# A change to a kernel

A Trainium2 kernel in raw Bass for eight cores. Each change is traced through the code before it is run; then its result is given, and at the end why.

## The inputs

From the reference program:

~~~python
kernel_name = 'mk_seq_preln_d1_jaxref_1024_64b1ea'
def setup_inputs(seed: int = 0):
    np.random.seed(seed)
    _w = jnp.asarray
    def _L0_attn_setup():
        import jax, jax.numpy as jnp
        import numpy as np
        N_IN = 1024
        KSIZE = 31
        PAD_L = 30
        HEADS = 16
        key = jax.random.key(seed)
        k1, k2 = jax.random.split(key)
        B, T, C = (2, 2048, N_IN)
        x = jax.random.normal(k1, (B, T, C), dtype=jnp.float32)
        w_lin = jax.random.normal(k2, (HEADS * KSIZE, C), dtype=jnp.float32) * (1.0 / np.sqrt(C))
        return {'x': x, 'w_lin': w_lin}
    _L0_attn_in = _L0_attn_setup()
    def _L0_ffn_setup():
        import jax, jax.numpy as jnp
        import numpy as np
        THRESH_FACTOR = 0.7
        def ternary_quantize(w):
            delta = THRESH_FACTOR * jnp.mean(jnp.abs(w))
            return jnp.where(w > delta, 1.0, jnp.where(w < -delta, -1.0, 0.0)).astype(w.dtype)
        key = jax.random.key(seed)
        k1, k2, k3 = jax.random.split(key, 3)
        B, S, D_IN, D_OUT = (8, 4096, 1024, 1024)
        inp = {'input': jax.random.normal(k1, (B, S, D_IN), dtype=jnp.float32), 'weight': jax.random.normal(k2, (D_OUT, D_IN), dtype=jnp.float32) * (1.0 / np.sqrt(D_IN)), 'alpha': jnp.ones((1,), dtype=jnp.float32), 'bias': jax.random.normal(k3, (D_OUT,), dtype=jnp.float32) * (1.0 / np.sqrt(D_IN))}
        return inp
    _L0_ffn_in = _L0_ffn_setup()
    _d = {
        "L0_attn_x": _L0_attn_in["x"],
        "L0_attn_w_lin": _L0_attn_in["w_lin"],
        "L0_ffn_weight": _L0_ffn_in["weight"],
        "L0_ffn_alpha": _L0_ffn_in["alpha"],
        "L0_ffn_bias": _L0_ffn_in["bias"],
    }
    _x0 = _d["L0_attn_x"]
    _d["L0_attn_x"] = jax.random.normal(jax.random.fold_in(jax.random.key(seed), 1), (4, 4096, 1024), dtype=_x0.dtype)
    del _x0
    return _d
~~~

## The kernel

This version passes the check below.

~~~python
import contextlib
import numpy as np
import concourse.bass as bass
import concourse.mybir as mybir
from concourse.bass_utils import run_bass_kernel_spmd
F32 = mybir.dt.float32
BF16 = mybir.dt.bfloat16
ALU = mybir.AluOpType
ACT = mybir.ActivationFunctionType
AX = mybir.AxisListType
NCORES = 8
T = 2048
C = 1024
H = 16
K = 31
R = 64
F = H * K
NT = T // 128
NC8 = C // 128
EPS = 1e-5
BROW = 128 * H
SROW = BROW + H
BOFF = 34 * H
BREAD = 32 * H
NSTG = 2
LT = 1
LN = 2
LS = 3
LB = 3
LX = LB + 1
LA = LX + 1
LF = 7
NI = NT + LF
NX1 = 7
NBN = 3
NXT2 = LF - LX
NSM = 4
EPITCH = H
def build_nc():
    nc = bass.Bass("TRN2", target_bir_lowering=False)
    x_d = nc.dram_tensor("x", [T, C], F32, kind="ExternalInput")
    halo_d = nc.dram_tensor("halo", [32, C], F32, kind="ExternalInput")
    wl_d = nc.dram_tensor("wl", [128, NC8 * F], F32, kind="ExternalInput")
    wt_d = nc.dram_tensor("wt", [128, NC8 * C], F32, kind="ExternalInput")
    bias_d = nc.dram_tensor("bias", [1, C], F32, kind="ExternalInput")
    alpha_d = nc.dram_tensor("alpha", [1, 1], F32, kind="ExternalInput")
    out_d = nc.dram_tensor("out", [T, C], F32, kind="ExternalOutput")
    stage_d = nc.dram_tensor("stage", [NSTG * 128 * SROW + BOFF], BF16, kind="Internal")
    al = nc.alloc_sbuf_tensor
    xs = al("xs", [128, NT * C], F32)
    wtern_at = (nc.sbuf_base + 31) // 32 * 32
    wtern = al("wtern", [128, NC8 * C], BF16)
    wlf = nc.alloc_sbuf_tensor_at("wlf", [128, NC8 * F], F32, offset=wtern_at)
    wlb = al("wlb", [128, NC8 * F], BF16)
    biasb = al("biasb", [128, C], F32)
    xh = al("xh", [64, C], F32)
    ident = al("ident", [128, 128], BF16)
    xn = al("xn", [128, NX1 * C], BF16)
    xhs = al("xhs", [128, NX1 * C], BF16)
    xnT = al("xnT", [128, 2 * C], BF16)
    lg = al("lg", [128, 2 * F], F32)
    ex = al("ex", [128, 2 * K * EPITCH], F32)
    wn = al("wn", [128, 2 * F], BF16)
    zero = al("zero", [128, SROW - F], BF16)
    wtf = al("wtf", [128, NC8 * C], F32)
    bn = al("bn", [128, NBN * BROW], BF16)
    bts = al("bts", [128, 2 * BROW], BF16)
    xn2 = al("xn2", [128, 2 * C], BF16)
    xn2T = al("xn2T", [128, NXT2 * C], BF16)
    onesf = al("onesf", [128, 128], F32)
    alphab = al("alphab", [128, 1], F32)
    nalpha = al("nalpha", [128, 1], F32)
    mhalf = al("mhalf", [128, 1], F32)
    st1 = al("st1", [128, (NT + 1) * 12], F32)
    st2 = al("st2", [128, NT * 12], F32)
    mv1 = al("mv1", [128, (NT + 1) * 2], F32)
    mv2 = al("mv2", [128, NT * 2], F32)
    ve1 = al("ve1", [128, NT + 1], F32)
    rs1 = al("rs1", [128, NT + 1], F32)
    nm1 = al("nm1", [128, NT + 1], F32)
    ve2 = al("ve2", [128, NT], F32)
    rp2 = al("rp2", [128, NT], F32)
    rs2 = al("rs2", [128, NT], F32)
    nm2 = al("nm2", [128, NT], F32)
    mx = al("mx", [128, NSM * H], F32)
    sums = al("sums", [128, NSM * H], F32)
    recs = al("recs", [128, NSM * H], F32)
    absp = al("absp", [128, 16], F32)
    dlt = al("dlt", [128, 2], F32)
    ps_t1 = nc.alloc_psum_tensor("ps_t1", [128, C], BF16)
    ps_t2 = nc.alloc_psum_tensor("ps_t2", [128, C], BF16)
    ps_wp = nc.alloc_psum_tensor("ps_wp", [128, 512], F32)
    ps_bt = nc.alloc_psum_tensor("ps_bt", [128, 1024], BF16)
    ps_pa = nc.alloc_psum_tensor("ps_pa", [128, C], F32)
    ps_ff = [nc.alloc_psum_tensor(f"ps_ff{i}", [128, 512], F32) for i in range(2)]
    stack = contextlib.ExitStack()
    def sem(name):
        return stack.enter_context(nc.semaphore(name))
    s_x = [sem(f"xl{i}") for i in range(NT)]
    s_halo = sem("halo")
    s_wl = [sem(f"wl{i}") for i in range(4)]
    s_wt = [sem(f"wt{i}") for i in range(4)]
    s_ba_ld = sem("bald")
    s_al_ld = sem("alld")
    s_prep = sem("prep")
    s_st = sem("st")
    s_mv1 = sem("mv1")
    s_ln1 = sem("ln1")
    s_n1h = sem("n1h")
    s_n1 = sem("n1")
    s_cast = sem("cast")
    s_casta = sem("casta")
    s_hs = [sem(f"hs{i}") for i in range(NX1)]
    s_t1 = sem("t1")
    s_te1 = sem("te1")
    s_wp = sem("wp")
    s_mx = sem("mx")
    s_sub = sem("sub")
    s_ex = sem("ex")
    s_sum = sem("sum")
    s_rec = sem("rec")
    s_mu = sem("mu")
    s_sw = [sem(f"sw{i}") for i in range(4)]
    s_rd = [sem(f"rd{i}") for i in range(NBN)]
    s_bt = sem("bt")
    s_ge = sem("ge")
    s_ag = sem("ag")
    s_x1 = sem("x1")
    s_st2 = sem("st2")
    s_mv2 = sem("mv2")
    s_ln2 = sem("ln2")
    s_n2 = sem("n2")
    s_ba = sem("ba")
    s_t2 = sem("t2")
    s_te2 = sem("te2")
    s_ff = sem("ff")
    s_out = sem("out")
    s_od = [sem(f"od{i}") for i in range(4)]
    s_absa = sem("absa")
    s_absv = sem("absv")
    s_abst = sem("abst")
    s_tot = sem("tot")
    s_dlt = sem("dlt")
    s_sg = sem("sg")
    s_tern = sem("tern")
    s_zd = sem("zd")
    s_zb = sem("zb")
    block = stack.enter_context(nc.Block())
    def xs_t(i, lo=0, n=C):
        return xs[:, i * C + lo:i * C + lo + n]
    def slot(t, i, n, size):
        s = i % n
        return t[:, s * size:(s + 1) * size]
    def hs_count(i):
        s, use = i % NX1, i // NX1
        return 32 * (use + 1) - (16 if s == 0 else 0)
    @block.sync
    def _(sync):
        sync.dma_start(xh[32:64, :], halo_d[:]).then_inc(s_halo, 16)
        def load_x(i):
            sync.dma_start(xs_t(i), x_d[i * 128:(i + 1) * 128, :]).then_inc(s_x[i], 16)
        load_x(0)
        load_x(1)
        for q in range(4):
            sync.dma_start(wlf[:, 2 * q * F:2 * (q + 1) * F],
                           wl_d[:, 2 * q * F:2 * (q + 1) * F]).then_inc(s_wl[q], 16)
        sync.dma_start(alphab[:], bass.AP(alpha_d, 0, [[0, 128], [1, 1]])).then_inc(s_al_ld, 16)
        load_x(2)
        def half_shift(i):
            sync.wait_ge(s_n1, i + 1)
            if i >= NX1:
                sync.wait_ge(s_ag, i - NX1 + 1)
            sync.dma_start(xhs[64:128, (i % NX1) * C:(i % NX1 + 1) * C],
                           xn[0:64, (i % NX1) * C:(i % NX1 + 1) * C]).then_inc(s_hs[i % NX1], 16)
            if i + 1 < NT:
                j = (i + 1) % NX1
                if i + 1 >= NX1:
                    sync.wait_ge(s_ag, i + 1 - NX1 + 1)
                sync.dma_start(xhs[0:64, j * C:(j + 1) * C],
                               xn[64:128, (i % NX1) * C:(i % NX1 + 1) * C]).then_inc(s_hs[j], 16)
        def stage_write(i):
            sync.wait_ge(s_mu, i + 1)
            if i == 0:
                sync.wait_ge(s_zd, 32)
            if i >= NSTG:
                j = i - NSTG
                sync.wait_ge(s_rd[j % NBN], 32 * (j // NBN + 1))
            sync.dma_start(bass.AP(stage_d, (i % NSTG) * 128 * SROW + BOFF, [[SROW, 128], [1, F]]),
                           wn[:, (i % 2) * F:(i % 2 + 1) * F]).then_inc(s_sw[i % 4], 16)
        def stage_read(i):
            sync.wait_ge(s_sw[i % 4], 16 * (i // 4 + 1))
            if i >= NBN:
                sync.wait_ge(s_bt, 2 * (i - NBN) + 2)
            o = (i % NBN) * BROW
            for hf in range(2):
                sync.dma_start(bn[64 * hf:64 * hf + 64, o + BREAD:o + BROW],
                               bass.AP(stage_d, ((i % NSTG) * 128 + hf * 64) * SROW + BREAD,
                                       [[BROW, 64], [1, BROW - BREAD]])).then_inc(s_rd[i % NBN], 16)
        def store(i):
            sync.wait_ge(s_out, 2 * i + 2)
            sync.dma_start(out_d[i * 128:(i + 1) * 128, :], xs_t(i)).then_inc(s_od[i % 4], 16)
        sync.wait_ge(s_zb, 1)
        sync.dma_start(bass.AP(stage_d, BOFF + F, [[NSTG * SROW, 128], [SROW, NSTG], [1, SROW - F]]),
                       bass.AP(zero, 0, [[SROW - F, 128], [0, NSTG], [1, SROW - F]])).then_inc(s_zd, 16)
        sync.dma_start(bass.AP(stage_d, 0, [[BOFF, 1], [1, BOFF]]), zero[0:1, 0:BOFF]).then_inc(s_zd, 16)
        half_shift(0)
        half_shift(1)
        for n in range(NI):
            if n <= LF:
                if n + LN < NT:
                    half_shift(n + LN)
                if 0 <= n - 1 < NT:
                    stage_write(n - 1)
                if 0 <= n - 2 < NT:
                    stage_read(n - 2)
            else:
                if 0 <= n - 2 < NT:
                    stage_read(n - 2)
                if n + LN < NT:
                    half_shift(n + LN)
                if 0 <= n - 1 < NT:
                    stage_write(n - 1)
            if n >= 3 and n + 5 < NT:
                load_x(n + 5)
            if n == 4:
                sync.dma_start(biasb[:], bass.AP(bias_d, 0, [[0, 128], [1, C]])).then_inc(s_ba_ld, 16)
            if 0 <= n - LF < NT:
                store(n - LF)
        for q in range(4):
            sync.wait_ge(s_od[q], 16 * (NT // 4))
    @block.gpsimd
    def _(gpsimd):
        gpsimd.memset(zero[:], 0.0)
        gpsimd.drain().then_inc(s_zb, 1)
        gpsimd.memset(ident[:], 1.0)
        gpsimd.memset(mhalf[:], -0.5)
        gpsimd.memset(onesf[:], 1.0)
        gpsimd.drain()
        gpsimd.affine_select(ident[:], ident[:], [[-1, 128]], ALU.is_equal, 0.0, base=0,
                             channel_multiplier=1)
        gpsimd.memset(xhs[0:32, 0:C], 0.0)
        gpsimd.drain().then_inc(s_prep, 1)
        def ln1(k):
            p = slice(32, 64) if k == 0 else slice(0, 128)
            gpsimd.wait_ge(s_mv1, k + 1)
            gpsimd.tensor_scalar(ve1[p, k:k + 1], mv1[p, 2 * k + 1:2 * k + 2], EPS, None, ALU.add)
            gpsimd.drain()
            gpsimd.tensor_tensor(rs1[p, k:k + 1], ve1[p, k:k + 1], mhalf[p, :], ALU.pow)
            gpsimd.drain()
            gpsimd.tensor_scalar(nm1[p, k:k + 1], mv1[p, 2 * k:2 * k + 1], rs1[p, k:k + 1], -1.0,
                                 ALU.mult, ALU.mult).then_inc(s_ln1, 1)
        def ln2(i):
            gpsimd.wait_ge(s_mv2, i + 1)
            gpsimd.tensor_scalar(ve2[:, i:i + 1], mv2[:, 2 * i + 1:2 * i + 2], EPS, None, ALU.add)
            gpsimd.drain()
            gpsimd.tensor_tensor(rp2[:, i:i + 1], ve2[:, i:i + 1], mhalf[:], ALU.pow)
            gpsimd.drain()
            gpsimd.tensor_scalar(rs2[:, i:i + 1], rp2[:, i:i + 1], alphab[:, 0:1], None, ALU.mult)
            gpsimd.tensor_scalar(nm2[:, i:i + 1], mv2[:, 2 * i:2 * i + 1], rp2[:, i:i + 1],
                                 nalpha[:, 0:1], ALU.mult, ALU.mult).then_inc(s_ln2, 1)
        def weights_mul(i):
            gpsimd.wait_ge(s_rec, i + 1)
            if i >= 2:
                gpsimd.wait_ge(s_sw[(i - 2) % 4], 16 * ((i - 2) // 4 + 1))
            o, e = (i % 2) * F, (i % 2) * K * EPITCH
            gpsimd.tensor_tensor(
                bass.AP(wn, o, [[2 * F, 128], [H, K], [1, H]]),
                bass.AP(ex, e, [[2 * K * EPITCH, 128], [EPITCH, K], [1, H]]),
                bass.AP(recs, (i % NSM) * H, [[NSM * H, 128], [0, K], [1, H]]),
                ALU.mult).then_inc(s_mu, 1)
        def bias_add(i):
            gpsimd.wait_ge(s_n2, i + 1)
            if i == 0:
                gpsimd.wait_ge(s_ba_ld, 16)
            gpsimd.tensor_tensor(xs_t(i), xs_t(i), biasb[:], ALU.add).then_inc(s_ba, 1)
        ln1(0)
        gpsimd.drain()
        ln1(1)
        ln1(2)
        for b in range(NBN):
            gpsimd.memset(bn[:, b * BROW:b * BROW + BREAD], 0.0)
        gpsimd.drain().then_inc(s_zb, 1)
        gpsimd.wait_ge(s_al_ld, 16)
        gpsimd.tensor_scalar(nalpha[:], alphab[:], -1.0, None, ALU.mult)
        gpsimd.drain()
        ln1(3)
        for n in range(NI):
            if 0 <= n - LA < NT:
                bias_add(n - LA)
            if 0 <= n - LX < NT:
                ln2(n - LX)
            if 0 <= n - 1 < NT:
                weights_mul(n - 1)
            if n + LS < NT:
                ln1(n + LS + 1)
        gpsimd.wait_ge(s_out, 2 * NT)
    @block.vector
    def _(vector):
        def stats1_in(k):
            if k == 0:
                return slice(32, 64), xh[32:64, 0:512], xh[32:64, 512:C]
            return slice(0, 128), xs_t(k - 1, 0, 512), xs_t(k - 1, 512, 512)
        def stats1_a(k):
            if k == 0:
                vector.wait_ge(s_halo, 16)
            else:
                vector.wait_ge(s_x[k - 1], 16)
            p, a, _ = stats1_in(k)
            vector.bn_stats(st1[p, 12 * k:12 * k + 6], a)
        def stats1_b(k):
            p, _, b = stats1_in(k)
            vector.bn_stats(st1[p, 12 * k + 6:12 * k + 12], b).then_inc(s_st, 1)
        def aggr1(k):
            p = stats1_in(k)[0]
            vector.wait_ge(s_st, k + 1)
            vector.bn_aggr(mv1[p, 2 * k:2 * k + 2], st1[p, 12 * k:12 * k + 12]).then_inc(s_mv1, 1)
        def residual(i):
            vector.wait_ge(s_ag, i + 1)
            vector.tensor_tensor(xs_t(i), ps_pa[:], xs_t(i), ALU.add).then_inc(s_x1, 1)
        def stats2(i):
            vector.wait_ge(s_x1, i + 1)
            vector.bn_stats(st2[:, 12 * i:12 * i + 6], xs_t(i, 0, 512))
            vector.bn_stats(st2[:, 12 * i + 6:12 * i + 12], xs_t(i, 512, 512)).then_inc(s_st2, 1)
        def aggr2(i):
            vector.wait_ge(s_st2, i + 1)
            vector.bn_aggr(mv2[:, 2 * i:2 * i + 2], st2[:, 12 * i:12 * i + 12]).then_inc(s_mv2, 1)
        def row_max(i):
            vector.wait_ge(s_wp, i + 1)
            vector.tensor_reduce(mx[:, (i % NSM) * H:(i % NSM + 1) * H].unsqueeze(2),
                                 bass.AP(ps_wp, 0, [[512, 128], [1, H], [H, K]]), AX.X, ALU.max,
                                 opt_input=False, opt_output=False).then_inc(s_mx, 1)
        def less_max(i):
            vector.wait_ge(s_mx, i + 1)
            if i >= 2:
                vector.wait_ge(s_ex, i - 1)
            vector.tensor_tensor(bass.AP(lg, (i % 2) * F, [[2 * F, 128], [H, K], [1, H]]),
                                 bass.AP(ps_wp, 0, [[512, 128], [H, K], [1, H]]),
                                 bass.AP(mx, (i % NSM) * H, [[NSM * H, 128], [0, K], [1, H]]),
                                 ALU.subtract).then_inc(s_sub, 1)
        def row_sums(i):
            vector.wait_ge(s_ex, i + 1)
            e = (i % 2) * K * EPITCH
            vector.tensor_reduce(sums[:, (i % NSM) * H:(i % NSM + 1) * H].unsqueeze(2),
                                 bass.AP(ex, e, [[2 * K * EPITCH, 128], [1, H], [EPITCH, K]]), AX.X, ALU.add,
                                 opt_input=False, opt_output=False).then_inc(s_sum, 1)
        def reciprocals(i):
            vector.wait_ge(s_sum, i + 1)
            vector.reciprocal(recs[:, (i % NSM) * H:(i % NSM + 1) * H], sums[:, (i % NSM) * H:(i % NSM + 1) * H]).then_inc(s_rec, 1)
        def out_half(i, hf):
            vector.wait_ge(s_ff, 2 * i + hf + 1)
            vector.wait_ge(s_ba, i + 1)
            vector.tensor_tensor(xs_t(i, 512 * hf, 512), ps_ff[hf][:], xs_t(i, 512 * hf, 512),
                                 ALU.add).then_inc(s_out, 1)
        for k in range(3):
            stats1_a(k)
            stats1_b(k)
            aggr1(k)
        for q in range(0, NC8, 2):
            vector.wait_ge(s_wl[q // 2], 16)
            vector.tensor_copy(wlb[:, q * F:(q + 1) * F], wlf[:, q * F:(q + 1) * F]).then_inc(s_cast, 1)
        stats1_a(3)
        stats1_b(3)
        aggr1(3)
        for n in range(NI):
            if 0 <= n - LX < NT:
                residual(n - LX)
            if 0 <= n - 1 < NT:
                row_sums(n - 1)
            if 0 <= n - LX < NT:
                stats2(n - LX)
            if 0 <= n - 1 < NT:
                reciprocals(n - 1)
            if 0 <= n - LX < NT:
                aggr2(n - LX)
            if n < NT:
                row_max(n)
            if n >= LX and n + LS < NT:
                stats1_a(n + LS + 1)
            if n < NT:
                less_max(n)
            if 0 <= n - LF < NT:
                out_half(n - LF, 0)
            if n < LX:
                stats1_a(n + LS + 1)
            if n + LS < NT:
                stats1_b(n + LS + 1)
            if 0 <= n - LF < NT:
                out_half(n - LF, 1)
            if n + LS < NT:
                aggr1(n + LS + 1)
            if 1 <= n <= 4:
                q = 2 * (n - 1)
                vector.wait_ge(s_wt[q // 2], 16)
                vector.tensor_reduce(absp[:, q:q + 1].unsqueeze(2), wtf[:, q * C:(q + 1) * C].unsqueeze(1),
                                     AX.X, ALU.add, apply_absolute_value=True).then_inc(s_absv, 1)
            if n == 4:
                vector.wait_ge(s_absv, 4)
                vector.wait_ge(s_absa, 4)
                vector.tensor_reduce(absp[:, 8:9].unsqueeze(2), absp[:, 0:8].unsqueeze(1), AX.X,
                                     ALU.add).then_inc(s_abst, 1)
                vector.wait_ge(s_tot, 1)
                vector.tensor_scalar(dlt[:, 0:1], ps_ff[0][:, 0:1], 0.7 / (C * C), None, ALU.mult).then_inc(s_dlt, 1)
            if n in (5, 6):
                for q in range(4 * (n - 5), 4 * (n - 5) + 4):
                    vector.wait_ge(s_sg, q + 1)
                    wt_q = wtern[:, q * C:(q + 1) * C]
                    vector.scalar_tensor_tensor(wt_q, wtf[:, q * C:(q + 1) * C], dlt[:, 0:1], wt_q,
                                                ALU.is_gt, ALU.min).then_inc(s_tern, 1)
    @block.scalar
    def _(scalar):
        def load_wt(q):
            scalar.dma_start(wtf[:, 2 * q * C:2 * (q + 1) * C],
                             wt_d[:, 2 * q * C:2 * (q + 1) * C]).then_inc(s_wt[q], 16)
        def load_x(i):
            scalar.dma_start(xs_t(i), x_d[i * 128:(i + 1) * 128, :]).then_inc(s_x[i], 16)
        def norm1(i):
            scalar.wait_ge(s_ln1, i + 2)
            if i >= NX1:
                scalar.wait_ge(s_ag, i - NX1 + 2)
            scalar.activation(slot(xn, i, NX1, C), xs_t(i), ACT.Identity, bias=nm1[:, i + 1:i + 2],
                              scale=rs1[:, i + 1:i + 2]).then_inc(s_n1, 1)
        def evac_t1(i):
            scalar.wait_ge(s_t1, i + 1)
            if i >= 2:
                scalar.wait_ge(s_wp, i - 1)
            scalar.copy(slot(xnT, i, 2, C), ps_t1[:]).then_inc(s_te1, 1)
        def exps(i):
            scalar.wait_ge(s_sub, i + 1)
            if i >= 2:
                scalar.wait_ge(s_mu, i - 1)
            o, e = (i % 2) * F, (i % 2) * K * EPITCH
            scalar.activation(bass.AP(ex, e, [[2 * K * EPITCH, 128], [EPITCH, K], [1, H]]),
                              bass.AP(lg, o, [[2 * F, 128], [H, K], [1, H]]), ACT.Exp).then_inc(s_ex, 1)
        def evac_band(i, g):
            scalar.wait_ge(s_bt, 2 * i + g + 1)
            if i >= 2 and g == 0:
                scalar.wait_ge(s_ag, i - 1)
            o = (i % 2) * BROW + g * 1024
            scalar.copy(bts[:, o:o + 1024], ps_bt[:]).then_inc(s_ge, 1)
        def norm2(i):
            scalar.wait_ge(s_ln2, i + 1)
            if i >= 2:
                scalar.wait_ge(s_t2, i - 1)
            scalar.activation(slot(xn2, i, 2, C), xs_t(i), ACT.Identity, bias=nm2[:, i:i + 1],
                              scale=rs2[:, i:i + 1]).then_inc(s_n2, 1)
        def evac_t2(i):
            scalar.wait_ge(s_t2, i + 1)
            if i >= NXT2:
                scalar.wait_ge(s_ff, 2 * (i - NXT2) + 2)
            scalar.copy(slot(xn2T, i, NXT2, C), ps_t2[:]).then_inc(s_te2, 1)
        scalar.wait_ge(s_ln1, 1)
        scalar.activation(xhs[32:64, 0:C], xh[32:64, :], ACT.Identity, bias=nm1[32:64, 0:1],
                          scale=rs1[32:64, 0:1]).then_inc(s_n1h, 1)
        norm1(0)
        evac_t1(0)
        norm1(1)
        for q in range(1, NC8, 2):
            scalar.wait_ge(s_wl[q // 2], 16)
            scalar.copy(wlb[:, q * F:(q + 1) * F], wlf[:, q * F:(q + 1) * F]).then_inc(s_casta, 1)
        load_x(3)
        load_wt(0)
        load_x(4)
        for n in range(NI):
            if n + LN < NT:
                norm1(n + LN)
            if 0 <= n - LB < NT:
                evac_band(n - LB, 0)
            if n + LT < NT:
                evac_t1(n + LT)
            if 0 <= n - LB < NT:
                evac_band(n - LB, 1)
            if 0 <= n - LX < NT:
                norm2(n - LX)
            if n < NT:
                exps(n)
            if 0 <= n - LX < NT:
                evac_t2(n - LX)
            if n < 3:
                load_wt(n + 1)
                load_x(n + 5)
            if 1 <= n <= 4:
                q = 2 * (n - 1) + 1
                scalar.wait_ge(s_wt[q // 2], 16)
                if q == 1:
                    scalar.wait_ge(s_cast, 4)
                    scalar.wait_ge(s_casta, 4)
                scalar.activation(wtern[:, q * C:(q + 1) * C], wtf[:, q * C:(q + 1) * C], ACT.Abs,
                                  accum_out=absp[:, q:q + 1]).then_inc(s_absa, 1)
            if n in (5, 6):
                scalar.wait_ge(s_dlt, 1)
                scalar.wait_ge(s_absa, 4)
                for q in range(4 * (n - 5), 4 * (n - 5) + 4):
                    scalar.activation(wtern[:, q * C:(q + 1) * C], wtf[:, q * C:(q + 1) * C], ACT.Sign,
                                      bias=dlt[:, 0:1]).then_inc(s_sg, 1)
    @block.tensor
    def _(tensor):
        tensor.wait_ge(s_prep, 1)
        def transposes1(i):
            tensor.wait_ge(s_n1, i + 1)
            if i >= 1:
                tensor.wait_ge(s_te1, i)
            src = slot(xn, i, NX1, C)
            for cc in range(NC8):
                mm = tensor.transpose(ps_t1[:, cc * 128:(cc + 1) * 128], src[:, cc * 128:(cc + 1) * 128],
                                      ident[:])
            mm.then_inc(s_t1, 1)
        def project(i):
            tensor.wait_ge(s_te1, i + 1)
            if i >= 1:
                tensor.wait_ge(s_sub, i)
            o = (i % 2) * C
            for cc in range(NC8):
                if i == 0:
                    tensor.wait_ge(s_casta if cc % 2 else s_cast, cc // 2 + 1)
                mm = tensor.matmul(ps_wp[:, 0:F], xnT[:, o + cc * 128:o + (cc + 1) * 128],
                                   wlb[:, cc * F:(cc + 1) * F], start=(cc == 0), stop=(cc == NC8 - 1))
            mm.then_inc(s_wp, 1)
        def band_transposes(i, g):
            if g == 0:
                tensor.wait_ge(s_rd[i % NBN], 32 * (i // NBN + 1))
                if i == 0:
                    tensor.wait_ge(s_zb, 2)
            if 2 * i + g >= 1:
                tensor.wait_ge(s_ge, 2 * i + g)
            o = (i % NBN) * BROW
            for h in range(8):
                band = bass.AP(bn, o + 8 * g + h, [[NBN * BROW, 128], [H, 128]])
                mm = tensor.transpose(ps_bt[:, h * 128:(h + 1) * 128], band, ident[:])
            mm.then_inc(s_bt, 1)
        def aggregate(i):
            tensor.wait_ge(s_hs[i % NX1], hs_count(i))
            if i == 0:
                tensor.wait_ge(s_n1h, 1)
            if i >= 1:
                tensor.wait_ge(s_x1, i)
            o = (i % 2) * BROW
            cur, half = slot(xn, i, NX1, C), slot(xhs, i, NX1, C)
            for h in range(H):
                if h % 8 == 0:
                    tensor.wait_ge(s_ge, 2 * i + h // 8 + 1)
                for hf, src in ((0, half), (1, cur)):
                    q = o + h * 128 + 64 * hf
                    mm = tensor.matmul(ps_pa[64 * hf:64 * hf + 64, h * R:(h + 1) * R], bts[:, q:q + 64],
                                       src[:, h * R:(h + 1) * R], start=True, stop=True)
            mm.then_inc(s_ag, 1)
        def transposes2(i):
            tensor.wait_ge(s_n2, i + 1)
            if i >= 1:
                tensor.wait_ge(s_te2, i)
            src = slot(xn2, i, 2, C)
            for cc in range(NC8):
                mm = tensor.transpose(ps_t2[:, cc * 128:(cc + 1) * 128], src[:, cc * 128:(cc + 1) * 128],
                                      ident[:])
            mm.then_inc(s_t2, 1)
        def feed_forward(i, hf):
            if hf == 0:
                tensor.wait_ge(s_te2, i + 1)
            if i >= 1:
                tensor.wait_ge(s_out, 2 * (i - 1) + hf + 1)
            o = (i % NXT2) * C
            for cc in range(NC8):
                if i == 0 and hf == 0:
                    tensor.wait_ge(s_tern, cc + 1)
                mm = tensor.matmul(ps_ff[hf][:], xn2T[:, o + cc * 128:o + (cc + 1) * 128],
                                   wtern[:, cc * C + 512 * hf:cc * C + 512 * hf + 512],
                                   start=(cc == 0), stop=(cc == NC8 - 1))
            mm.then_inc(s_ff, 1)
        transposes1(0)
        for n in range(NI):
            if n < NT:
                project(n)
            if 0 <= n - LB < NT:
                band_transposes(n - LB, 0)
            if n + LT < NT:
                transposes1(n + LT)
            if 0 <= n - LF < NT:
                feed_forward(n - LF, 0)
            if 0 <= n - LB < NT:
                band_transposes(n - LB, 1)
            if 0 <= n - LF < NT:
                feed_forward(n - LF, 1)
            if 0 <= n - LB < NT:
                aggregate(n - LB)
            if 0 <= n - LX < NT:
                transposes2(n - LX)
            if n == 4:
                tensor.wait_ge(s_abst, 1)
                tensor.matmul(ps_ff[0][:, 0:1], onesf[:], absp[:, 8:9], start=True, stop=True).then_inc(s_tot, 1)
    stack.close()
    return nc
def make_inputs(x, wl, wf, al_, bi):
    x = np.asarray(x, dtype=np.float32)
    wl = np.asarray(wl, dtype=np.float32)
    wf = np.asarray(wf, dtype=np.float32)
    wl = wl.reshape(H, K, C).transpose(1, 0, 2).reshape(F, C)
    wlp = np.ascontiguousarray(wl.T.reshape(NC8, 128, F).transpose(1, 0, 2).reshape(128, NC8 * F))
    wtp = np.ascontiguousarray(wf.T.reshape(NC8, 128, C).transpose(1, 0, 2).reshape(128, NC8 * C))
    al_ = np.asarray(al_, dtype=np.float32).reshape(1, 1)
    bi = np.asarray(bi, dtype=np.float32).reshape(1, C)
    in_maps = []
    for c in range(NCORES):
        seq, half = c // 2, c % 2
        xs_ = np.ascontiguousarray(x[seq, half * T:(half + 1) * T])
        if half == 0:
            haloa = np.zeros((32, C), dtype=np.float32)
        else:
            haloa = np.ascontiguousarray(x[seq, half * T - 32:half * T])
        in_maps.append({"x": xs_, "halo": haloa, "wl": wlp, "wt": wtp, "bias": bi, "alpha": al_})
    return in_maps
def kernel(L0_attn_x, L0_attn_w_lin, L0_ffn_weight, L0_ffn_alpha, L0_ffn_bias):
    in_maps = make_inputs(L0_attn_x, L0_attn_w_lin, L0_ffn_weight, L0_ffn_alpha, L0_ffn_bias)
    nc = build_nc()
    res = run_bass_kernel_spmd(nc, in_maps, core_ids=list(range(NCORES)))
    out = np.empty((4, 4096, C), dtype=np.float32)
    for c in range(NCORES):
        seq, half = c // 2, c % 2
        out[seq, half * T:(half + 1) * T] = res.results[c]["out"]
    return out
~~~

## The check

Each version is built for the chip and then run in the instruction-level simulator with its race detector on. The run must end, and the outputs must be finite and agree with the reference within bounds. A version can fail by a data race, a semaphore race, a deadlock, NaN or inf, wrong values, a read of memory that it has not written, or a refusal by the build. The simulator fills memory that was never written with NaN and refuses most reads of bytes that still belong to an earlier tile.

## Change 1, to the kernel above

~~~diff
--- before.py
+++ after.py
@@ -19,9 +19,9 @@
 NC8 = C // 128
 EPS = 1e-5
 BROW = 128 * H
-SROW = BROW + H
-BOFF = 34 * H
-BREAD = 32 * H
+BWIN = 64 * H
+SROW = BWIN + H
+BOFF = 2 * H
 NSTG = 2
 LT = 1
 LN = 2
@@ -53,17 +53,19 @@
     wlf = nc.alloc_sbuf_tensor_at("wlf", [128, NC8 * F], F32, offset=wtern_at)
     wlb = al("wlb", [128, NC8 * F], BF16)
     biasb = al("biasb", [128, C], F32)
-    xh = al("xh", [64, C], F32)
+    xh = al("xh", [128, C], F32)
+    xnh = al("xnh", [128, C], BF16)
     ident = al("ident", [128, 128], BF16)
     xn = al("xn", [128, NX1 * C], BF16)
-    xhs = al("xhs", [128, NX1 * C], BF16)
     xnT = al("xnT", [128, 2 * C], BF16)
     lg = al("lg", [128, 2 * F], F32)
     ex = al("ex", [128, 2 * K * EPITCH], F32)
     wn = al("wn", [128, 2 * F], BF16)
     zero = al("zero", [128, SROW - F], BF16)
     wtf = al("wtf", [128, NC8 * C], F32)
+    bn_at = (nc.sbuf_base + 31) // 32 * 32
     bn = al("bn", [128, NBN * BROW], BF16)
+    bnz = nc.alloc_sbuf_tensor_at("bnz", [128, NBN * BROW // 2], F32, offset=bn_at)
     bts = al("bts", [128, 2 * BROW], BF16)
     xn2 = al("xn2", [128, 2 * C], BF16)
     xn2T = al("xn2T", [128, NXT2 * C], BF16)
@@ -110,7 +112,6 @@
     s_n1 = sem("n1")
     s_cast = sem("cast")
     s_casta = sem("casta")
-    s_hs = [sem(f"hs{i}") for i in range(NX1)]
     s_t1 = sem("t1")
     s_te1 = sem("te1")
     s_wp = sem("wp")
@@ -151,12 +152,9 @@
     def slot(t, i, n, size):
         s = i % n
         return t[:, s * size:(s + 1) * size]
-    def hs_count(i):
-        s, use = i % NX1, i // NX1
-        return 32 * (use + 1) - (16 if s == 0 else 0)
     @block.sync
     def _(sync):
-        sync.dma_start(xh[32:64, :], halo_d[:]).then_inc(s_halo, 16)
+        sync.dma_start(xh[96:128, :], halo_d[:]).then_inc(s_halo, 16)
         def load_x(i):
             sync.dma_start(xs_t(i), x_d[i * 128:(i + 1) * 128, :]).then_inc(s_x[i], 16)
         load_x(0)
@@ -166,36 +164,34 @@
                            wl_d[:, 2 * q * F:2 * (q + 1) * F]).then_inc(s_wl[q], 16)
         sync.dma_start(alphab[:], bass.AP(alpha_d, 0, [[0, 128], [1, 1]])).then_inc(s_al_ld, 16)
         load_x(2)
-        def half_shift(i):
-            sync.wait_ge(s_n1, i + 1)
-            if i >= NX1:
-                sync.wait_ge(s_ag, i - NX1 + 1)
-            sync.dma_start(xhs[64:128, (i % NX1) * C:(i % NX1 + 1) * C],
-                           xn[0:64, (i % NX1) * C:(i % NX1 + 1) * C]).then_inc(s_hs[i % NX1], 16)
-            if i + 1 < NT:
-                j = (i + 1) % NX1
-                if i + 1 >= NX1:
-                    sync.wait_ge(s_ag, i + 1 - NX1 + 1)
-                sync.dma_start(xhs[0:64, j * C:(j + 1) * C],
-                               xn[64:128, (i % NX1) * C:(i % NX1 + 1) * C]).then_inc(s_hs[j], 16)
         def stage_write(i):
             sync.wait_ge(s_mu, i + 1)
             if i == 0:
                 sync.wait_ge(s_zd, 32)
             if i >= NSTG:
                 j = i - NSTG
-                sync.wait_ge(s_rd[j % NBN], 32 * (j // NBN + 1))
+                sync.wait_ge(s_rd[j % NBN], 80 * (j // NBN + 1))
             sync.dma_start(bass.AP(stage_d, (i % NSTG) * 128 * SROW + BOFF, [[SROW, 128], [1, F]]),
                            wn[:, (i % 2) * F:(i % 2 + 1) * F]).then_inc(s_sw[i % 4], 16)
         def stage_read(i):
             sync.wait_ge(s_sw[i % 4], 16 * (i // 4 + 1))
+            if i == 0:
+                sync.wait_ge(s_zb, 2)
             if i >= NBN:
                 sync.wait_ge(s_bt, 2 * (i - NBN) + 2)
             o = (i % NBN) * BROW
-            for hf in range(2):
-                sync.dma_start(bn[64 * hf:64 * hf + 64, o + BREAD:o + BROW],
-                               bass.AP(stage_d, ((i % NSTG) * 128 + hf * 64) * SROW + BREAD,
-                                       [[BROW, 64], [1, BROW - BREAD]])).then_inc(s_rd[i % NBN], 16)
+            for j in range(4):
+                at = ((i % NSTG) * 128 + 32 * j) * SROW
+                if j == 0:
+                    for c, lo in ((96, 0), (0, 32)):
+                        sync.dma_start(bn[0:32, o + c * H:o + (c + 32) * H],
+                                       bass.AP(stage_d, at + lo * H, [[BWIN, 32], [1, 32 * H]])).then_inc(
+                                           s_rd[i % NBN], 16)
+                else:
+                    c = 32 * (j - 1)
+                    sync.dma_start(bn[32 * j:32 * j + 32, o + c * H:o + (c + 64) * H],
+                                   bass.AP(stage_d, at, [[BWIN, 32], [1, BWIN]])).then_inc(
+                                       s_rd[i % NBN], 16)
         def store(i):
             sync.wait_ge(s_out, 2 * i + 2)
             sync.dma_start(out_d[i * 128:(i + 1) * 128, :], xs_t(i)).then_inc(s_od[i % 4], 16)
@@ -203,23 +199,11 @@
         sync.dma_start(bass.AP(stage_d, BOFF + F, [[NSTG * SROW, 128], [SROW, NSTG], [1, SROW - F]]),
                        bass.AP(zero, 0, [[SROW - F, 128], [0, NSTG], [1, SROW - F]])).then_inc(s_zd, 16)
         sync.dma_start(bass.AP(stage_d, 0, [[BOFF, 1], [1, BOFF]]), zero[0:1, 0:BOFF]).then_inc(s_zd, 16)
-        half_shift(0)
-        half_shift(1)
         for n in range(NI):
-            if n <= LF:
-                if n + LN < NT:
-                    half_shift(n + LN)
-                if 0 <= n - 1 < NT:
-                    stage_write(n - 1)
-                if 0 <= n - 2 < NT:
-                    stage_read(n - 2)
-            else:
-                if 0 <= n - 2 < NT:
-                    stage_read(n - 2)
-                if n + LN < NT:
-                    half_shift(n + LN)
-                if 0 <= n - 1 < NT:
-                    stage_write(n - 1)
+            if 0 <= n - 2 < NT:
+                stage_read(n - 2)
+            if 0 <= n - 1 < NT:
+                stage_write(n - 1)
             if n >= 3 and n + 5 < NT:
                 load_x(n + 5)
             if n == 4:
@@ -238,10 +222,11 @@
         gpsimd.drain()
         gpsimd.affine_select(ident[:], ident[:], [[-1, 128]], ALU.is_equal, 0.0, base=0,
                              channel_multiplier=1)
-        gpsimd.memset(xhs[0:32, 0:C], 0.0)
+        gpsimd.drain()
+        gpsimd.memset(xnh[64:96, :], 0.0)
         gpsimd.drain().then_inc(s_prep, 1)
         def ln1(k):
-            p = slice(32, 64) if k == 0 else slice(0, 128)
+            p = slice(96, 128) if k == 0 else slice(0, 128)
             gpsimd.wait_ge(s_mv1, k + 1)
             gpsimd.tensor_scalar(ve1[p, k:k + 1], mv1[p, 2 * k + 1:2 * k + 2], EPS, None, ALU.add)
             gpsimd.drain()
@@ -277,8 +262,7 @@
         gpsimd.drain()
         ln1(1)
         ln1(2)
-        for b in range(NBN):
-            gpsimd.memset(bn[:, b * BROW:b * BROW + BREAD], 0.0)
+        gpsimd.memset(bnz[:], 0.0)
         gpsimd.drain().then_inc(s_zb, 1)
         gpsimd.wait_ge(s_al_ld, 16)
         gpsimd.tensor_scalar(nalpha[:], alphab[:], -1.0, None, ALU.mult)
@@ -298,7 +282,7 @@
     def _(vector):
         def stats1_in(k):
             if k == 0:
-                return slice(32, 64), xh[32:64, 0:512], xh[32:64, 512:C]
+                return slice(96, 128), xh[96:128, 0:512], xh[96:128, 512:C]
             return slice(0, 128), xs_t(k - 1, 0, 512), xs_t(k - 1, 512, 512)
         def stats1_a(k):
             if k == 0:
@@ -449,8 +433,8 @@
                 scalar.wait_ge(s_ff, 2 * (i - NXT2) + 2)
             scalar.copy(slot(xn2T, i, NXT2, C), ps_t2[:]).then_inc(s_te2, 1)
         scalar.wait_ge(s_ln1, 1)
-        scalar.activation(xhs[32:64, 0:C], xh[32:64, :], ACT.Identity, bias=nm1[32:64, 0:1],
-                          scale=rs1[32:64, 0:1]).then_inc(s_n1h, 1)
+        scalar.activation(xnh[96:128, :], xh[96:128, :], ACT.Identity, bias=nm1[96:128, 0:1],
+                          scale=rs1[96:128, 0:1]).then_inc(s_n1h, 1)
         norm1(0)
         evac_t1(0)
         norm1(1)
@@ -517,9 +501,7 @@
             mm.then_inc(s_wp, 1)
         def band_transposes(i, g):
             if g == 0:
-                tensor.wait_ge(s_rd[i % NBN], 32 * (i // NBN + 1))
-                if i == 0:
-                    tensor.wait_ge(s_zb, 2)
+                tensor.wait_ge(s_rd[i % NBN], 80 * (i // NBN + 1))
             if 2 * i + g >= 1:
                 tensor.wait_ge(s_ge, 2 * i + g)
             o = (i % NBN) * BROW
@@ -528,20 +510,20 @@
                 mm = tensor.transpose(ps_bt[:, h * 128:(h + 1) * 128], band, ident[:])
             mm.then_inc(s_bt, 1)
         def aggregate(i):
-            tensor.wait_ge(s_hs[i % NX1], hs_count(i))
             if i == 0:
                 tensor.wait_ge(s_n1h, 1)
             if i >= 1:
                 tensor.wait_ge(s_x1, i)
             o = (i % 2) * BROW
-            cur, half = slot(xn, i, NX1, C), slot(xhs, i, NX1, C)
+            cur = slot(xn, i, NX1, C)
+            prev = xnh if i == 0 else slot(xn, i - 1, NX1, C)
             for h in range(H):
                 if h % 8 == 0:
                     tensor.wait_ge(s_ge, 2 * i + h // 8 + 1)
-                for hf, src in ((0, half), (1, cur)):
-                    q = o + h * 128 + 64 * hf
-                    mm = tensor.matmul(ps_pa[64 * hf:64 * hf + 64, h * R:(h + 1) * R], bts[:, q:q + 64],
-                                       src[:, h * R:(h + 1) * R], start=True, stop=True)
+                q, c = o + h * 128, slice(h * R, (h + 1) * R)
+                tensor.matmul(ps_pa[0:64, c], bts[0:64, q:q + 64], cur[0:64, c], start=True, stop=False)
+                tensor.matmul(ps_pa[0:64, c], bts[64:128, q:q + 64], prev[64:128, c], start=False, stop=True)
+                mm = tensor.matmul(ps_pa[64:128, c], bts[:, q + 64:q + 128], cur[:, c], start=True, stop=True)
             mm.then_inc(s_ag, 1)
         def transposes2(i):
             tensor.wait_ge(s_n2, i + 1)
~~~

### Trace

1. The hunks, in order.
- Constants: `BWIN = 64 * H` = 1024, `SROW` = 1040, `BOFF` = 32; `BREAD` goes.
- Buffers: `xh` becomes 128 rows, `xnh` is new, `xhs` goes, and `bnz` is an F32 alias over `bn`.
- Semaphores: `s_hs` and `hs_count` go.
- Sync: the halo lands at `xh[96:128]`; `half_shift` goes; `stage_read` issues five DMAs (`s_rd` counts 80); it waits `s_zb` at 2; reads now precede writes on every trip.
- GpSimd: `xnh[64:96]` is zeroed; `ln1(0)` uses partitions 96..127; one memset of `bnz`.
- Vector and scalar: the halo uses partitions 96..127, and the scalar engine writes `xnh[96:128]`.
- Tensor: the `s_zb` and `s_hs` waits go; `aggregate` makes three matmuls per head into `ps_pa`.

2. Staging geometry. `stage_write` puts token t, tap k at t·65H + 2H + kH. `stage_read` reads group j from 32j·65H with pitch 64H, so local row p sees tap k at c = p + 2 + k. At p = 0 that is 2..32; at p = 31 it is 33..63, the last column of the window. The source token is t − 30 + k = 32j + c − 32. For j = 1, 2, 3 the bn column starts at 32(j−1), so the bn column equals the source token. For j = 0, c 0..31 goes to columns 96..127 (the previous tile) and c 32..63 to columns 0..31. The mapping is right.

3. Are the off-band elements of the window zero? Row data is 31H and the gap is SROW − F = 544 = 34H. Row p at c = 0 lies (p + 2)H before its own row's data, at most 33H, inside the gap. Row 0 at c = 63 is 61H after its start, also inside a gap. The gap DMA covers 128·2 rows and ends at 32 + 256·1040, the tensor's size; the first 32 elements come from `zero[0:1, 0:BOFF]`. Group 3 of a slot ends at 96·65H + 2048H = 8288H, below 8320H, so it does not touch the next slot. `s_zd` at 32 precedes the first write, hence every read. Closed.

4. Who writes the rest of `bn`? `gpsimd.memset(bnz[:], 0.0)` covers 3072 F32 = 12288 bytes, and `bn` is 3·2048·2 = 12288 bytes. `bn_at` is the rounded base just before `bn`; `wtf` takes 32768 bytes, a multiple of 32. The drain raises `s_zb` to 2; `sync.wait_ge(s_zb, 2)` stands before read 0, and sync issues reads 1 and 2 later. Tensor waits `s_rd`, which follows those DMAs, so the removed tensor wait is covered transitively. Each later trip writes the same window, so the zeros outside it persist.

5. Counts and reuse. Two DMAs at j = 0 plus three more give 5·16 = 80, matching both waits. Read 3 waits `s_bt` ≥ 2, which itself follows tensor's wait on `s_rd[0]` ≥ 80, so increments of two uses do not mix. Write 2 waits `s_rd[0]` ≥ 80, after read 0 has left stage slot 0.

6. Does the new sync order lock? Trip 1 issues write 0; trip 2 read 0, then write 1; trip 3 read 1, then write 2 (waits for read 0). Middle trip n = 8: read 6 needs write 6 (trip 7) and `s_bt` ≥ 8, band 3, at tensor trip 6, whose read was issued at sync trip 5. `store(1)` needs feed-forward 1 at tensor trip 8, which needs read 5, issued at sync trip 7. Last read, 15, is issued at n = 17; tensor uses it at n = 18. `load_x` runs ahead of the vector's use. No cycle.

7. The halo. `xh[96:128]` is written by DMA; `ln1(0)` fills columns 0 of `ve1`, `rs1` and `nm1` on partitions 96..127, using `mhalf`, which was memset earlier over all 128. The scalar engine writes `xnh[96:128]`; GpSimd zeros `xnh[64:96]` before `s_prep`. Tensor waits both `s_prep` and `s_n1h`. Rows 64..95 meet zero weights and hold finite zeros. Rows 0..63 of `xnh` are never written, and never read, since only `prev[64:128, c]` is used.

8. `xn` reuse without `s_hs`. Aggregate i reads slots i and i−1. `transposes1(i)` earlier on tensor waited `s_n1` ≥ i + 1. `norm1(7)` overwrites slot 0 after `s_ag` ≥ 2, meaning aggregates 0 and 1 (the latter reads tile 0 as `prev`) are done. Closed by `scalar.wait_ge(s_ag, i - NX1 + 2)`.

9. Aggregate arithmetic. For outputs 0..63 the nonzero columns are 0..63 (current tile) and 96..127 (previous), matched by the two half matmuls. For outputs 64..127 they are 32..127, all current. The first matmul has `start=True` on quadrants 0 and 1 and sets the bits of its 64 columns; the second has `start=False` and adds; the third touches quadrants 2 and 3. In program order the sums are right.

10. Are the first two matmuls ordered in the array? `bts[0:64]` with `cur[0:64]` occupies rows 0..63; `bts[64:128]` with `prev[64:128]` occupies rows 64..127. Both write `ps_pa[0:64, c]`: head 0 columns 0..63 of the first bank, head 15 columns 960..1023 of the second. They are different row tiles writing the same bank and quadrants. The Trainium skill's PSUM page says different row tiles may not access one bank at the same time, that software must synchronise them, and that it measured `PSUM_COLLISION` for such writes at four or more fp32 columns per matmul; here there are 64. The skill's TensorE page describes matmuls of distinct row groups running concurrently, starting about 4 ns apart. No semaphore or other instruction stands between the two lines.

11. Does another rule order them? The same TensorE page says matmuls start and end in program order. That ends the second after the first but does not stop both writing during their overlap. In the old code both halves used all 128 rows, hence one row tile with different column tiles, which the skill allows. The pair therefore remains unordered, 16 times in each aggregate.

12. Space: `xhs` frees 14336 bytes, `xnh` adds 2048, and `zero` shrinks; `xh` had 4096 bytes on every partition already. Operands start at 64 or 96 and match across each instruction.

13. Weighing. The staging, counts, halo and buffer reuse close. One fault remains: the row-tile pair into one bank of `ps_pa`, present from `aggregate(0)` on every schedule. Whether the detector models overlap inside TensorE is not shown, and if it treats that queue as serial the values come out right. The forecast is a PSUM bank conflict at `aggregate`, with a pass as a substantial alternative.

Verdict before the run: it fails with a data race (chance of passing: 45 in 100).

### Result

The version failed with a data race.

~~~text
PsumBankConflict: PSUM bank conflict (core 0): PE WRITE(ps_pa) and the earlier PE WRITE(ps_pa) both use PSUM bank 4, partitions 0-31, and nothing orders them: the earlier instruction is PE instruction #89 and engine PE is only synchronized with PE instructions through #72. PSUM collision: two Tensor Engine matmuls from different row tiles (stationary operands at SBUF partitions 0 and 64, tiling mode 64x64) write the same PSUM bank quadrant (partitions 0-63 and 0-63) without ordering. The PE array runs different row tiles of one tiling mode concurrently; on trn2 this is NRT error 1004 (PSUM_COLLISION) at 4 or more fp32 columns per matmul and silently wrong sums at 1-2 columns.
Prior Instruction I-1512 :  PE Matmult out=[dt.float32@ps_pa_set:[[1024, 64], [1, 64]]] in=[dt.bfloat16@xn_set:[[7168, 64], [1, 64]], dt.bfloat16@bts_set:[[4096, 64], [1, 64]]] start_tensor_calc=True stop_tensor_calc=False tile_size=(64, 64) tile_position=(0, 0) 
Current Instruction I-1513 :  PE Matmult out=[dt.float32@ps_pa_set:[[1024, 64], [1, 64]]] in=[dt.bfloat16@xnh_set+65536:[[1024, 64], [1, 64]], dt.bfloat16@bts_set+262144:[[4096, 64], [1, 64]]] start_tensor_calc=False stop_tensor_calc=True tile_size=(64, 64) tile_position=(64, 0) 
~~~

## Trying a fix

Step 10 found this fault. PE instructions I-1512 and I-1513 are the adjacent `cur[0:64, c]` and `prev[64:128, c]` matmuls, row tiles 0 and 64, both on bank 4 of `ps_pa`. The next head's first matmul meets the same conflict behind the second, so both handovers need completion waits.

~~~diff
--- before.py
+++ after.py
@@ -127,4 +127,5 @@
     s_ge = sem("ge")
     s_ag = sem("ag")
+    s_row = sem("row")
     s_x1 = sem("x1")
     s_st2 = sem("st2")
@@ -522,6 +523,10 @@
                     tensor.wait_ge(s_ge, 2 * i + h // 8 + 1)
                 q, c = o + h * 128, slice(h * R, (h + 1) * R)
-                tensor.matmul(ps_pa[0:64, c], bts[0:64, q:q + 64], cur[0:64, c], start=True, stop=False)
-                tensor.matmul(ps_pa[0:64, c], bts[64:128, q:q + 64], prev[64:128, c], start=False, stop=True)
+                tensor.matmul(ps_pa[0:64, c], bts[0:64, q:q + 64], cur[0:64, c],
+                              start=True, stop=False).then_inc(s_row, 1)
+                tensor.wait_ge(s_row, 2 * (i * H + h) + 1)
+                tensor.matmul(ps_pa[0:64, c], bts[64:128, q:q + 64], prev[64:128, c],
+                              start=False, stop=True).then_inc(s_row, 1)
+                tensor.wait_ge(s_row, 2 * (i * H + h) + 2)
                 mm = tensor.matmul(ps_pa[64:128, c], bts[:, q + 64:q + 128], cur[:, c], start=True, stop=True)
             mm.then_inc(s_ag, 1)
~~~

Each half matmul raises `s_row` on completion and tensor waits before the other row tile can write, so both directions are ordered and each head's accumulation still closes before the next `start=True`. The third matmul writes partitions 64 to 127 only. The count reaches 512, each wait following its own increment, so no lock arises. The remaining risk is a fault in the new staging order or halo that the first message hid; the trace found none. Chance of passing: 86 in 100.

The patched version passed the check.

The run confirms that completion waits on `s_row` clear the check; the version was not run on a chip. It cures the fault and keeps the staging and `xnh`, giving up the overlap of the two half matmuls. "The next head's first matmul meets the same conflict" fails from head 7 to head 8, which changes bank; after head 15, `s_x1` already orders the next aggregate. No run tested either wait alone.

## Why change 1 failed

Different row tiles run concurrently and may not write one PSUM bank at once, so software must synchronise them: the rule is on the PSUM page of the Trainium skill. Before the change both output halves used all 128 rows, hence one row tile, and wrote different quadrants from different column tiles.

A chip would be harmed too: the skill measured error 1004 at four or more fp32 columns per matmul.

The trace in hindsight. Step 10 decided it, and step 11 rightly declined to take program order for ordering. Neither names the handover from one head's second matmul to the next head's first within a bank. One side statement is false. Step 12: "Operands start at 64 or 96 and match across each instruction". The first matmul starts at partition 0 throughout, the second reads from 64 but writes `ps_pa` from 0, and the third reads from 0 but writes from 64. The counts 80, 12288, 8288H and 14336 recount correctly. The result settles the doubt in step 13: the detector does model overlap inside TensorE.

To carry over. When matmuls on different SBUF start partitions write one PSUM bank, whether they accumulate or write disjoint columns, check whether they become different row tiles of one tiling mode on the same bank and quadrant, and check the handover to the next group in that bank as well; TensorE program order alone does not make that safe.
